# A change to a kernel

A Trainium2 kernel in raw Bass for eight cores. Each change is traced through the code before it is run; then its result is given, and at the end why.

## The inputs

From the reference program:

~~~python
kernel_name = 'mk_macaron_d1_jaxref_1024_a3c2a1'
def setup_inputs(seed: int = 0):
    np.random.seed(seed)
    _w = jnp.asarray
    def _L0_attn_setup():
        import jax, jax.numpy as jnp
        import numpy as np
        import math
        N_HEADS, D_HEAD, D_MODEL = (16, 64, 1024)
        B, S = (4, 2048)
        NEG_MASK = -100000.0
        key = jax.random.key(seed)
        ks = jax.random.split(key, 9)
        bound = math.sqrt(6.0 / (D_MODEL + D_HEAD))
        def w(k):
            return jax.random.uniform(k, (N_HEADS, D_MODEL, D_HEAD), jnp.float32, -bound, bound)
        return {'x': jax.random.normal(ks[0], (B, S, D_MODEL), jnp.float32), 'Q_w': w(ks[1]), 'Q_b': jnp.zeros((N_HEADS, D_HEAD), jnp.float32), 'K_w': w(ks[2]), 'K_b': jnp.zeros((N_HEADS, D_HEAD), jnp.float32), 'V_w': w(ks[3]), 'V_b': jnp.zeros((N_HEADS, D_HEAD), jnp.float32), 'O_w': jax.random.uniform(ks[4], (N_HEADS, D_HEAD, D_MODEL), jnp.float32, -bound, bound), 'O_b': jnp.zeros((D_MODEL,), jnp.float32)}
    _L0_attn_in = _L0_attn_setup()
    def _L0_ffn_setup():
        import jax, jax.numpy as jnp
        import numpy as np
        D_MODEL, D_FF, RANK = (1024, 4096, 256)
        B, S = (4, 4096)
        key = jax.random.key(seed)
        ks = jax.random.split(key, 7)
        return {'x': jax.random.normal(ks[0], (B, S, D_MODEL), dtype=jnp.float32), 'U1': jax.random.normal(ks[1], (D_MODEL, RANK), dtype=jnp.float32) * 0.02, 'V1': jax.random.normal(ks[2], (RANK, D_FF), dtype=jnp.float32) * 0.02, 'b1': jnp.zeros((D_FF,), dtype=jnp.float32), 'U2': jax.random.normal(ks[3], (D_FF, RANK), dtype=jnp.float32) * 0.02, 'V2': jax.random.normal(ks[4], (RANK, D_MODEL), dtype=jnp.float32) * 0.02, 'b2': jnp.zeros((D_MODEL,), dtype=jnp.float32)}
    _L0_ffn_in = _L0_ffn_setup()
    _d = {
        "L0_attn_x": _L0_attn_in["x"],
        "L0_attn_Q_w": _L0_attn_in["Q_w"],
        "L0_attn_Q_b": _L0_attn_in["Q_b"],
        "L0_attn_K_w": _L0_attn_in["K_w"],
        "L0_attn_K_b": _L0_attn_in["K_b"],
        "L0_attn_V_w": _L0_attn_in["V_w"],
        "L0_attn_V_b": _L0_attn_in["V_b"],
        "L0_attn_O_w": _L0_attn_in["O_w"],
        "L0_attn_O_b": _L0_attn_in["O_b"],
        "L0_ffn_U1": _L0_ffn_in["U1"],
        "L0_ffn_V1": _L0_ffn_in["V1"],
        "L0_ffn_b1": _L0_ffn_in["b1"],
        "L0_ffn_U2": _L0_ffn_in["U2"],
        "L0_ffn_V2": _L0_ffn_in["V2"],
        "L0_ffn_b2": _L0_ffn_in["b2"],
    }
    _x0 = _d["L0_attn_x"]
    _d["L0_attn_x"] = jax.random.normal(jax.random.fold_in(jax.random.key(seed), 1), (8, 2048, 1024), dtype=_x0.dtype)
    del _x0
    return _d
~~~

## The kernel

This version passes the check below. Parts that the changes do not touch are left out, as marked.

~~~python
import numpy as np
import ml_dtypes
import concourse.bass as bass
import concourse.mybir as mybir
from concourse.bass_utils import run_bass_kernel_spmd
F32 = mybir.dt.float32
BF16 = mybir.dt.bfloat16
AF = mybir.ActivationFunctionType
OP = mybir.AluOpType
AX = mybir.AxisListType
S = 2048
D = 1024
NM = D // 128
NP = 8
RK = 256
DF = 4096
NF = DF // 128
TC = 512
NCH = S // TC
EPS = 1e-5
KB = 1024
C_B1, C_B2, C_QB, C_KB, C_OB, NCOL = 0, 32, 40, 48, 56, 64
class Queue:
# ... lines 24 to 29 left out
    def need(self, *tokens):
        for t in tokens:
            if t is None:
                continue
            if isinstance(t, list):
                self.need(*t)
                continue
            sem, val = t
            if self.passed.get(id(sem), 0) >= val:
                continue
            self.passed[id(sem)] = val
            self.items.append(lambda e, sem=sem, val=val: e.wait_ge(sem, val))
    def do(self, fn):
        self.n += 1
        self.items.append(lambda e, fn=fn: fn(e).then_inc(self.sem, 1))
        return (self.sem, self.n)
    def run(self, fn):
        self.items.append(fn)
# ... lines 48 to 52 left out
class Landing:
# ... lines 54 to 56 left out
    def load(self, q, out, src):
        self.n += 16
        q.items.append(lambda e, out=out, src=src: e.dma_start(out, src).then_inc(self.sem, 16))
        return (self.sem, self.n)
def build_nc(debug=()):
# ... lines 62 to 74 left out
    d_vb = dram("vb", [1, D])
# ... lines 76 to 82 left out
    dbg = {n: dram("dbg_" + n, [NCH, 128, NM, TC], kind="ExternalOutput") for n in debug}
    PE, ACT, DVE, POOL, SP = (Queue(nc, n) for n in ("pe", "act", "dve", "pool", "sp"))
# ... lines 85 to 90 left out
    def at(name, shape, dt, off):
        return nc.alloc_sbuf_tensor_at(name, [128] + shape, dt, offset=off)
    R_X, R_YB, R_AT = region(64 * KB), region(32 * KB), region(32 * KB)
    R_V, R_QK, R_PT, R_W = region(24 * KB), region(24 * KB), region(8 * KB), region(16 * KB)
    R_SQ, R_RS, R_VAR = region(8 * KB), region(4 * KB), region(4 * KB)
    R_C = region(5 * KB)
    x = at("x", [NCH, NM, TC], F32, R_X)
    yb = at("yb", [NCH, NM, TC], BF16, R_YB)
    attn = at("attn", [NCH, NP, TC], BF16, R_AT)
    sq = at("sq", [NM, TC], BF16, R_SQ)
    rstd = at("rstd", [2, TC], F32, R_RS)
    var = at("var", [2, TC], F32, R_VAR)
    cbf = at("cb", [4, 128], BF16, R_C)
    sel = at("cfs", [2, 128], F32, R_C + KB)
    cols = at("cols", [NCOL], F32, R_C + 2 * KB)
    small = at("small", [32], F32, R_C + 2 * KB + 256)
    vbr = at("vbr", [256], F32, R_C + 3 * KB)
    ones = cbf[:, 0, :]
    blk2 = cbf[:, 1, :]
    mask = cbf[:, 2:4, :]
    epsc = small[:, 0:1]
    b2h = small[:, 1:9]
    nmax = small[:, 9:17]
    ucol = small[:, 17:21]
    nbias = small[:, 21:25]
    ps = nc.alloc_psum_tensor("ps", [128, 8, 512], F32)
    bank_free = {b: None for b in range(8)}
    ld_cb, ld_cf, ld_cols, ld_vb = (Landing(nc, n) for n in ("cb", "cf", "cols", "vb"))
    t_cb = ld_cb.load(SP, cbf[:, :, :], d_cb)
    ld_x = [[Landing(nc, f"x{c}{i}") for i in range(4)] for c in range(NCH)]
    t_x = [[None] * 4 for _ in range(NCH)]
    def load_x(c, i):
        t_x[c][i] = ld_x[c][i].load(SP, x[:, c, 2 * i:2 * i + 2, :], d_x[c, :, 2 * i:2 * i + 2, :])
    t_eps = POOL.do(lambda e: e.memset(epsc, EPS))
    def ln_cast(c, i, xb, x_ready, free=None):
        DVE.need(x_ready, free)
        return DVE.do(lambda e: e.tensor_copy(xb[:, 2 * i:2 * i + 2, :], x[:, c, 2 * i:2 * i + 2, :]))
    def ln_square(i, xb, ready, free, on_act=False):
        o, a = sq[:, 2 * i:2 * i + 2, :], xb[:, 2 * i:2 * i + 2, :]
        if on_act:
            ACT.need(ready, free)
            return ACT.do(lambda e: e.activation(o, a, AF.Square))
        POOL.need(ready, free)
        return POOL.do(lambda e: e.tensor_tensor(o, a, a, OP.mult))
    def ln_sum(b, tiles, ready):
        PE.need(bank_free[b])
        t = None
        for m in range(NM):
            PE.need(ready[m // 2])
            f = lambda e, m=m: e.matmul(ps[:, b, :], ones, tiles[:, m, :], start=(m == 0), stop=(m == NM - 1))
            if m < NM - 1:
                PE.run(f)
            else:
# ... lines 144 to 184 stand in the diff
        PE.need(F["t_pb"][c], F["t_v1"][fc // 4], F["t_gelu"].get(g - 3), bank_free[b])
        bank_free[b] = None
        PE.run(lambda e: e.matmul(ps[:, b, :], F["v1"][:, fc // 4, 0, 128 * (fc % 4):128 * (fc % 4 + 1)],
                                  F["pb"][:, c % 2, 0, :], start=True, stop=False))
        t = PE.do(lambda e: e.matmul(ps[:, b, :], F["v1"][:, fc // 4, 1, 128 * (fc % 4):128 * (fc % 4 + 1)],
                                     F["pb"][:, c % 2, 1, :], start=False, stop=True))
        if fc == NF - 1:
            F["pb_free"][c % 2] = t
        ACT.need(t, F["t_u2"].get(g - 4), t_cols)
        F["t_gelu"][g] = ACT.do(lambda e: e.activation(
            F["hb"][:, g % 4, :], ps[:, b, :], AF.Gelu_apprx_tanh, bias=cols[:, C_B1 + fc:C_B1 + fc + 1]))
    def ffn_u2(F, g):
        c, fc = divmod(g, NF)
        PE.need(F["t_gelu"][g], F["t_u2w"][fc // 4])
        t = None
        for m in range(2):
            if fc == 0:
                PE.need(bank_free[3 + m])
            f = lambda e, m=m: e.matmul(ps[:, 3 + m, :], F["u2"][:, fc, 128 * m:128 * (m + 1)],
                                        F["hb"][:, g % 4, :], start=(fc == 0), stop=(fc == NF - 1))
            if m == 0:
                PE.run(f)
# ... lines 207 to 209 left out
        if fc == NF - 1:
# ... lines 211 to 213 left out
            t1 = ACT.do(lambda e: e.activation(F["qm"][:, c % 2, 1, :], ps[:, 4, :], AF.Copy, scale=0.5))
# ... lines 215 to 227 left out
        bank_free[b] = t
        return t
    def new_ffn(**kw):
        F = dict(t_pb={}, t_gelu={}, t_u2={}, t_qm={}, pb_free=[None, None], qm_free=[None, None],
                 rstd0_free=None)
# ... lines 233 to 241 left out
    pb = at("pb", [2, 2, TC], BF16, R_QK + 4 * KB)
# ... lines 243 to 260 left out
    t1 = ln_sum(5, xb0, cast0)
    t2 = ln_sum(6, sq, sq0)
# ... lines 263 to 266 left out
        u1_cast.append(POOL.do(lambda e, i=i: e.tensor_copy(
            u1b[:, 4 * i:4 * i + 4, :].rearrange("p c r -> p (c r)"), stg[:, u1_st[i][0], :])))
# ... lines 269 to 286 left out
    bank_free[7] = t
    tk = u1_chunk(F1, 0, (5, 6), xb0, cast0)
# ... lines 289 to 310 left out
    t_yb = [None] * NCH
    L = {}
# ... lines 313 to 341 left out
    def f1_break(c):
# ... lines 343 to 347 left out
        if c + 1 < NCH:
            tk = u1_chunk(F1, c + 1, (6, 7), yb[:, c + 1], None)
# ... lines 350 to 353 left out
    def put(c, s, fn, *args):
        extra.setdefault(NF * c + s, []).append(lambda: fn(*args))
    for c in range(NCH):
# ... lines 357 to 373 left out
        if c + 1 < NCH:
            put(c, 2, f1_stat, c + 1, 5, 6)
        for m in range(8):
            put(c, 4 + (3 * m) // 2, ln2_tile, c - 1, m, vb[m % 3])
        put(c, 18, ln2_stat, c - 1, 7, 5)
        put(c, 21, f1_break, c)
        for m in range(8):
            put(c, 22 + m, ln2_scale, c - 1, m)
    for c in range(1, NCH - 1):
        for i in range(4):
            put(c - 1, 29 + i // 2, ln1_prep, c + 1, i)
        put(c - 1, 31, ln1_squares, c + 1)
    ld_sc = [Landing(nc, f"sc{i}") for i in range(4)]
    t_sc = []
    def keep_weights():
        SP.need(F1["t_v1"], F1["t_u2w"], F1["t_u1"], F1["t_v2"])
        t_sc.extend([ld_sc[0].load(SP, s_v1, v1b[:, :, :, :]), ld_sc[1].load(SP, s_u2, u2b[:, :, :]),
                     ld_sc[2].load(SP, s_u1, u1b[:, :, :]), ld_sc[3].load(SP, s_v2, v2b[:, :, :])])
    put(1, 4, keep_weights)
    V = [at(f"V{i}", [16, 2, 192], BF16, R_V + 12 * KB * i) for i in range(2)]
    QZ = [at(f"QZ{i}", [2, S], BF16, R_QK + 12 * KB * i) for i in range(2)]
    KM = [at(f"KM{i}", [S], BF16, R_QK + 12 * KB * i + 8 * KB) for i in range(2)]
    pt = at("pt", [4, 2, TC], BF16, R_PT)
    wqk = at("wqk", [2, NM, 128], BF16, R_W)
    wvb = at("wvb", [NM, 256], BF16, R_W + 4 * KB)
# ... lines 399 to 405 stand in the diff
    wq_free = [None, None]
    wv_free = [None]
    vslot_free = [None, None]
    t_V = {}
    t_QK = {}
    qk_free = [None, None]
    t_nb = {}
# ... lines 413 to 446 stand in the diff
            f = lambda e, k=k: e.matmul(ps[:, b, :], wqk[:, which, k, :], yb[:, ch, k, :],
                                        start=(k == 0), stop=(k == NM - 1))
            if k < NM - 1:
                PE.run(f)
                yield 1
            else:
                t = PE.do(f)
        if ch == NCH - 1:
            wq_free[which] = t
        n = nsq_n[0] % 4
        nsq_n[0] += 1
        nsq = nsq_b if p == 0 else nsq_a
        csl = slice(TC * ch, TC * (ch + 1))
        DVE.need(t, qk_free[s], t_cols)
        toks = []
        if which == 0:
            for h in range(2):
                r = slice(64 * h, 64 * h + 64)
                toks.append(DVE.do(lambda e, r=r, h=h: e.tensor_scalar(
                    QZ[s][r, h, csl], ps[r, b, :], cols[r, C_QB + p:C_QB + p + 1], None, OP.add)))
        else:
            toks.append(DVE.do(lambda e: e.tensor_scalar(
                KM[s][:, csl], ps[:, b, :], cols[:, C_KB + p:C_KB + p + 1], None, OP.add)))
        bank_free[b] = toks[-1]
        t_QK.setdefault(p, []).extend(toks)
        POOL.need(toks, nsq_free[n])
        if which == 0:
            for h in range(2):
                r = slice(64 * h, 64 * h + 64)
                POOL.need(POOL.drained())
                tn = POOL.do(lambda e, r=r, h=h: e.tensor_tensor(
                    nsq[r, n, :], QZ[s][r, h, csl], QZ[s][r, h, csl], OP.mult))
            POOL.need(tn)
        else:
            tn = POOL.do(lambda e: e.tensor_tensor(nsq[:, n, :], KM[s][:, csl], KM[s][:, csl], OP.mult))
        L["n", p, which, ch] = (n, tn)
        yield 1
# ... lines 484 to 490 stand in the diff
        DVE.need(t)
        j = 4 * which + ch
        t = DVE.do(lambda e: e.tensor_reduce(nmax[:, j:j + 1], ps[:, b, :], AX.X, OP.max))
        bank_free[b] = t
        L["m", p] = t
        yield 1
    def bound(p):
        DVE.need(L["m", p])
        t = DVE.do(lambda e: e.tensor_reduce(ucol[:, 0:2], nmax.rearrange("p (a b) -> p a b", a=2), AX.X, OP.max))
        DVE.need(t)
        t = DVE.do(lambda e: e.scalar_tensor_tensor(ucol[:, 2:3], ucol[:, 0:1], 1e-12, ucol[:, 1:2],
                                                    OP.max, OP.mult))
        DVE.need(t)
        t = DVE.do(lambda e: e.tensor_scalar(ucol[:, 2:3], ucol[:, 2:3], 1e-30, None, OP.max))
        ACT.need(t)
        t = ACT.do(lambda e: e.activation(ucol[:, 3:4], ucol[:, 2:3], AF.Ln))
# ... lines 507 to 513 stand in the diff
            if h == 0:
                PE.run(f)
            else:
                t = PE.do(f)
        DVE.need(t, L.get(("qkend", p - 2)))
        t = DVE.do(lambda e: e.tensor_copy(nbias[:, 2 * (p % 2):2 * (p % 2) + 2], ps[:, b, 0:2]))
# ... lines 520 to 548 stand in the diff
    def wqk_load(p, which):
# ... lines 550 to 565 stand in the diff
    def vb_load(gr):
        SP.need(L.get(("vbuse", gr - 1)))
        t_vb[0] = ld_vb.load(SP, vbr[:, :], d_vb[0:1, 256 * gr:256 * (gr + 1)].partition_broadcast(128))
    t_cf = ld_cf.load(SP, sel[:, :, :], d_cf)
    t_one, t_z = [], []
    def v_ones(i):
        POOL.need(st_free)
        t_one.append(POOL.do(lambda e: e.memset(V[i][:, :, :, 64:128], 1.0)))
    def q_zeros(i):
        for h in range(2):
            r = slice(64 - 64 * h, 128 - 64 * h)
            POOL.need(POOL.drained())
            t_z.append(POOL.do(lambda e, h=h, r=r: e.memset(QZ[i][r, h, :], 0.0)))
        POOL.need(POOL.drained())
    for w in range(2):
# ... lines 581 to 589 stand in the diff
        if g < NCH * NF:
            if g == 0:
                for fn in extra.pop(0, []):
                    fn()
            ffn_v1(F1, g)
        for fn in extra.pop(g, []):
            fn()
        if g >= 2:
            ffn_u2(F1, g - 2)
    assert not extra, extra.keys()
    vslot_free = [t_one, t_one]
    qk_free[1] = t_z[:2]
    POOL.need(F1["t_u2"][127], F1["t_gelu"][127])
    q_zeros(0)
    for m in range(NM):
        if m % 2 == 0:
            for w in range(2):
# ... lines 607 to 646 stand in the diff
    ORDER = [(0, 0), (1, 0), (0, 1), (1, 1), (2, 0), (2, 1), (3, 0), (3, 1)]
    ORDER7 = [(0, 0), (0, 1), (1, 0), (1, 1), (2, 0), (2, 1), (3, 0), (3, 1)]
    steps = []
    for p in range(NP):
        for it, (c, h) in enumerate(ORDER7 if p == NP - 1 else ORDER):
            n = 2 * c + 2
# ... lines 653 to 659 stand in the diff
        return max(0, 128 * (kt - 4 * c))
    def qk_step(i):
        p, c, h, r, n, it = steps[i]
        s = (p + 1) % 2
        lo = 256 if r == n - 1 else 0
        sl = i % 2
        PE.need(t_e.get(i - 2), t_QK[p])
        if i < 2:
            PE.need(bank_free[2 * sl], bank_free[2 * sl + 1])
        t = None
        for j in range(2):
            kt = 2 * r + j
            f = lambda e, j=j, kt=kt: e.matmul(
                ps[:, 2 * sl + j, lo:TC], KM[s][:, 128 * kt:128 * (kt + 1)],
                QZ[s][:, h, TC * c + lo:TC * (c + 1)], start=True, stop=True)
            if j == 0:
                PE.run(f)
# ... lines 677 to 679 left out
        ACT.need(t, t_av.get(i - 4), t_nb[p])
        if i < 4:
            ACT.need(t_sc)
# ... lines 683 to 691 left out
        if r == n - 1 and (i + 1 == len(steps) or steps[i + 1][0] != p):
            L["qkend", p] = t_e[i]
            qk_free[s] = t
    def av_step(i):
        p, c, h, r, n, it = steps[i]
        gr, pr = p // 2, p % 2
        b = 4 + it % 2
        if r == 0:
            PE.need(bank_free[b])
        PE.need(L["pt", i], [t_V[gr, 2 * r + j] for j in range(2)], t_one)
        t = None
        for j in range(2):
            kt = 2 * r + j
            lo = tile_cols(c, kt)
            f = lambda e, kt=kt, lo=lo, j=j: e.matmul(
                ps[:, b, lo:TC], V[gr % 2][:, kt, pr, 64 * h:64 * h + 128], pt[:, i % 4, j, lo:TC],
                start=(kt == 0), stop=(kt == 4 * c + 3), skip_group_check=True)
            if j == 0:
                PE.run(f)
            else:
                t = PE.do(f)
        t_av[i] = t
        if r < n - 1:
            return
# ... lines 716 to 782 stand in the diff
    u1c = at("u1c", [NM, RK], BF16, R_QK + 20 * KB)
    pb2 = at("pb2", [2, 2, TC], BF16, R_V + 8 * KB)
    v1c = at("v1c", [8, 2, 512], BF16, R_YB)
    u2c = at("u2c", [NF, RK], BF16, R_YB + 16 * KB)
    v2c = at("v2c", [2, D], BF16, R_V + 12 * KB)
    qm2 = at("qm2", [2, 2, TC], BF16, R_V + 16 * KB)
    hb2 = at("hb2", [4, TC], BF16, R_PT)
    ld_wo = [Landing(nc, f"wo{i}") for i in range(3)]
    F2 = new_ffn(u1=u1c, v1=v1c, u2=u2c, v2=v2c, hb=hb2, pb=pb2, qm=qm2)
    t_wo = [None] * NM
    t_x2 = [[None] * NM for _ in range(NCH)]
    wos_free = [None] * 3
    def wo_load(m):
        SP.need(wos_free[m % 3], vslot_free[0])
        L["wo", m] = ld_wo[m % 3].load(SP, wos[:, m % 3], d_wo[m])
    def wo_cast(m, q):
# ... lines 799 to 805 stand in the diff
            PE.need([t_at[k, c, h] for h in range(2)])
            f = lambda e, k=k: e.matmul(ps[:, b, :], wo[:, m, k, :], attn[:, c, k, :],
                                        start=(k == 0), stop=(k == NP - 1))
            if k < NP - 1:
                PE.run(f)
                yield 1
            else:
                t = PE.do(f)
        L["oend"] = t
        DVE.need(t, t_cols)
        t = DVE.do(lambda e: e.scalar_tensor_tensor(
            x[:, c, m, :], ps[:, b, :], cols[:, C_OB + m:C_OB + m + 1], x[:, c, m, :], OP.add, OP.add))
# ... lines 818 to 834 stand in the diff
            wo_load(m + 3)
    def ffn2_weights():
        SP.need(L["ybend"], t_sc)
        F2["t_v1"] = [ld_sc[0].load(SP, v1c[:, :, :, :], s_v1)] * 8
        F2["t_u2w"] = [ld_sc[1].load(SP, u2c[:, :, :], s_u2)] * 8
        SP.need(L["qk6"])
        F2["t_u1"] = ld_sc[2].load(SP, u1c[:, :, :], s_u1)
# ... lines 842 to 932 stand in the diff
    F2["t_v2"] = ld_sc[3].load(SP, v2c[:, :, :], s_v2)
    F2["qm_free"] = [[t_av[len(steps) - 1]], [t_av[len(steps) - 1]]]
    for b in range(4):
        bank_free[b] = t_e[len(steps) - 1 - (1 if (len(steps) - 1) % 2 != b // 2 else 0)]
    for g in range(-4, 0):
        F2["t_u2"][g] = t_av[len(steps) - 1]
# ... lines 939 to 945 stand in the diff
        SP.need(t)
        ld_out.load(SP, d_out[c, :, m, :], x[:, c, m, :])
    def f2_stat(c, b1, b2):
        a = ln_sum(b1, xb3[c % 2], L["c3", c])
        b = ln_sum(b2, sq, L["s3", c])
        L["sq3f"] = b
        L["v3", c] = ln_var(0, b1, a, b2, b, F2["rstd0_free"])
    def f2_break(c):
        t = ln_rstd(0, 1, L["v3", c + 1])
# ... lines 955 to 969 stand in the diff
        if g < NCH * NF:
            ffn_v1(F2, g)
        for fn in extra.pop(g, []):
            fn()
        if g >= 2:
            ffn_u2(F2, g - 2)
    assert not extra
    for m in range(NM):
        out_tile(3, m, (5, 6, 7)[m % 3])
    SP.need((ld_out.sem, ld_out.n))
    with nc.Block() as blk:
        blk.sync(SP.play)
# ... lines 982 to 984 left out
        blk.gpsimd(POOL.play)
    return nc
def host_inputs(inputs):
    f = lambda n: np.asarray(inputs["L0_" + n])
    x = f("attn_x")
    def proj(w):
        w = w.transpose(1, 0, 2).reshape(NM, 128, NP, 128)
# ... lines 992 to 1006 left out
    common = dict(
        u1=c(f("ffn_U1").reshape(2, 4, 128, RK).transpose(0, 2, 1, 3)),
# ... lines 1009 to 1024 left out
~~~

## The check

Each version is built for the chip and then run in the instruction-level simulator with its race detector on. The run must end, and the outputs must be finite and agree with the reference within bounds. A version can fail by a data race, a semaphore race, a deadlock, NaN or inf, wrong values, a read of memory that it has not written, or a refusal by the build. The simulator fills memory that was never written with NaN and refuses most reads of bytes that still belong to an earlier tile. The race detector takes semaphore waits and drains, with what follows from them, as order. Queue order serves between TensorE's matmuls and transposes, except in the row-tile case below; on another engine it does not order a compute instruction's write after an earlier compute instruction's read, whatever the distance. It also counts as data races, when nothing orders them, two engines on one PSUM bank and 32-partition quadrant, reads included; two matmuls from different row tiles of one tiling mode into one bank and quadrant; and two Pool instructions in which different Q7 cores both read or both write the same 16 partitions, the cores being counted from each operand's start partition. A wait on an engine's compute instruction covers its earlier compute instructions. Most reads of SBUF or PSUM bytes last written under another tensor's name are refused, padding included.

## Change 1, to the kernel above

~~~diff
--- before.py
+++ after.py
@@ -144,41 +144,42 @@
                 t = PE.do(f)
         return t
     def ln_var(slot, b1, t1, b2, t2, free):
+        return ln_var2(slot, b2, t2, ln_var1(slot, b1, t1, free))
+    def ln_var1(slot, b1, t1, free):
         ACT.need(t1, free)
-        ta = ACT.do(lambda e: e.activation(rstd[:, slot, :], ps[:, b1, :], AF.Square))
-        bank_free[b1] = ta
-        DVE.need(ta, t2)
-        td = DVE.do(lambda e: e.tensor_tensor(var[:, slot, :], ps[:, b2, :], rstd[:, slot, :], OP.subtract))
-        bank_free[b2] = td
-        return td
+        bank_free[b1] = ACT.do(lambda e: e.activation(rstd[:, slot, :], ps[:, b1, :], AF.Square))
+        return bank_free[b1]
+    def ln_var2(slot, b2, t2, t_sq):
+        DVE.need(t_sq, t2)
+        bank_free[b2] = DVE.do(lambda e: e.tensor_tensor(var[:, slot, :], ps[:, b2, :], rstd[:, slot, :], OP.subtract))
+        return bank_free[b2]
     def ln_rstd(lo, hi, ready):
         ACT.need(ready, t_eps)
         t = ACT.do(lambda e: e.activation(var[:, lo:hi, :], var[:, lo:hi, :], AF.Ln, bias=epsc))
         ACT.need(t)
         return ACT.do(lambda e: e.activation(rstd[:, lo:hi, :], var[:, lo:hi, :], AF.Exp, scale=-0.5))
+    def u1_half(F, c, m, b, xb, ready):
+        PE.need(bank_free[b], ready, F["t_u1"])
+        t = None
+        for k in range(NM):
+            f = lambda e, k=k: e.matmul(ps[:, b, :], F["u1"][:, k, 128 * m:128 * (m + 1)], xb[:, k, :],
+                                        start=(k == 0), stop=(k == NM - 1))
+            if k < NM - 1:
+                PE.run(f)
+            else:
+                t = PE.do(f)
+        return t
+    def u1_evict_half(F, c, m, b, tok, t_rstd):
+        DVE.need(tok, t_rstd, F["pb_free"][c % 2])
+        t = DVE.do(lambda e: e.tensor_tensor(F["pb"][:, c % 2, m, :], ps[:, b, :], rstd[:, 0, :], OP.mult))
+        bank_free[b] = t
+        F["t_pb"].setdefault(c, []).append(t)
+        F["rstd0_free"] = t
     def u1_chunk(F, c, banks, xb, ready):
-        toks = []
+        return [u1_half(F, c, m, banks[m], xb, ready) for m in range(2)]
+    def u1_evict(F, c, banks, toks, t_rstd):
         for m in range(2):
-            b = banks[m]
-            PE.need(bank_free[b], ready, F["t_u1"])
-            for k in range(NM):
-                f = lambda e, b=b, k=k, m=m: e.matmul(
-                    ps[:, b, :], F["u1"][:, k, 128 * m:128 * (m + 1)], xb[:, k, :],
-                    start=(k == 0), stop=(k == NM - 1))
-                if k < NM - 1:
-                    PE.run(f)
-                else:
-                    toks.append(PE.do(f))
-        return toks
-    def u1_evict(F, c, banks, toks, t_rstd):
-        out = []
-        for m in range(2):
-            DVE.need(toks[m], t_rstd, F["pb_free"][c % 2])
-            out.append(DVE.do(lambda e, m=m: e.tensor_tensor(
-                F["pb"][:, c % 2, m, :], ps[:, banks[m], :], rstd[:, 0, :], OP.mult)))
-            bank_free[banks[m]] = out[-1]
-        F["t_pb"][c] = out
-        F["rstd0_free"] = out[-1]
+            u1_evict_half(F, c, m, banks[m], toks[m], t_rstd)
     def ffn_v1(F, g):
         c, fc = divmod(g, NF)
         b = g % 3
@@ -399,7 +400,7 @@
     wst = at("wst", [2, NM, 128], F32, R_W + 8 * KB)
     nsq_a = at("nsq_a", [4, TC], BF16, R_SQ)
     nsq_b = at("nsq_b", [4, TC], BF16, R_PT)
-    LR = at("LR", [2, TC], F32, R_SQ + 4 * KB)
+    LR = [at("LR0", [TC], F32, R_RS + 2 * KB), at("LR1", [TC], F32, R_VAR + 2 * KB)]
     ld_w = [Landing(nc, f"w{i}") for i in range(2)]
     w_stage_free = [None, None]
     t_w = {}
@@ -413,34 +414,39 @@
     nsq_free = [t_sc] * 4
     nsq_n = [0]
     ab_n = [0]
-    def aux_bank():
+    def main_bank():
         ab_n[0] += 1
         return 6 + ab_n[0] % 2
+    def side_bank():
+        return 6 + (ab_n[0] + 1) % 2
     def w_load(i, src, free=None):
         SP.need(w_stage_free[i], free)
         return ld_w[i].load(SP, wst[:, i], src)
     def w_cast(i, t_ld, dst, free):
         POOL.need(t_ld, free)
         return POOL.do(lambda e: e.tensor_copy(dst, wst[:, i]))
-    def w_center(i, t_cast, dst):
-        b = aux_bank()
-        PE.need(t_cast, bank_free[b])
-        t = None
-        for k in range(NM):
-            f = lambda e, k=k: e.matmul(ps[:, b, 0:128], ones, dst[:, k, :], start=(k == 0), stop=(k == NM - 1))
-            if k < NM - 1:
-                PE.run(f)
-            else:
-                t = PE.do(f)
-        DVE.need(t)
-        t = DVE.do(lambda e: e.tensor_tensor(dst, wst[:, i], ps[:, b:b + 1, 0:128].broadcast_to([128, NM, 128]),
-                                             OP.subtract))
+    def w_center(pieces):
+        b = side_bank()
+        out = []
+        for n, (i, t_cast, dst) in enumerate(pieces):
+            PE.need(t_cast, bank_free[b])
+            for k in range(NM):
+                f = lambda e, k=k, n=n, dst=dst: e.matmul(ps[:, b, 128 * n:128 * n + 128], ones, dst[:, k, :],
+                                                          start=(k == 0), stop=(k == NM - 1))
+                if k < NM - 1:
+                    PE.run(f)
+                else:
+                    t = PE.do(f)
+            DVE.need(t)
+            t = DVE.do(lambda e, n=n, i=i, dst=dst: e.tensor_tensor(
+                dst, wst[:, i], ps[:, b:b + 1, 128 * n:128 * n + 128].broadcast_to([128, NM, 128]), OP.subtract))
+            w_stage_free[i] = t
+            out.append(t)
         bank_free[b] = t
-        w_stage_free[i] = t
-        return t
+        return out
     def qk_proj(p, which, ch):
         s = (p + 1) % 2
-        b = aux_bank()
+        b = main_bank()
         PE.need(t_w["qk"[which], p], t_yb[ch], bank_free[b])
         t = None
         for k in range(NM):
@@ -484,7 +490,7 @@
     def norm(p, which, ch):
         n, tn = L["n", p, which, ch]
         nsq = nsq_b if p == 0 else nsq_a
-        b = aux_bank()
+        b = side_bank()
         PE.need(tn, bank_free[b])
         t = PE.do(lambda e: e.matmul(ps[:, b, :], blk2, nsq[:, n, :], start=True, stop=True))
         nsq_free[n] = t
@@ -507,7 +513,7 @@
         ACT.need(t)
         L["u", p] = ACT.do(lambda e: e.activation(ucol[:, 3:4], ucol[:, 3:4], AF.Exp, scale=0.5))
     def bound_out(p):
-        b = aux_bank()
+        b = side_bank()
         PE.need(L["u", p], bank_free[b], t_cf)
         for h in range(2):
             f = lambda e, h=h: e.matmul(ps[:, b, h:h + 1], sel[:, h, :], ucol[:, 3:4], start=True, stop=True)
@@ -520,29 +526,31 @@
         bank_free[b] = t
         t_nb[p] = t
         yield 1
-    def v_proj(gr, kt):
-        b = aux_bank()
-        PE.need(t_w["v", gr], t_yb[kt // 4], bank_free[b])
-        t = None
-        for k in range(NM):
-            f = lambda e, k=k: e.matmul(ps[:, b, 0:256], yb[:, kt // 4, k, 128 * (kt % 4):128 * (kt % 4 + 1)],
-                                        wvb[:, k, :], start=(k == 0), stop=(k == NM - 1))
-            if k < NM - 1:
-                PE.run(f)
-                if k % 2:
-                    yield 1
-            else:
-                t = PE.do(f)
-        if kt == 15:
+    def v_proj(gr, kt0):
+        b = main_bank()
+        PE.need(t_w["v", gr], t_yb[kt0 // 4], bank_free[b])
+        for kt in (kt0, kt0 + 1):
+            o = 256 * (kt - kt0)
+            for k in range(NM):
+                f = lambda e, k=k, kt=kt, o=o: e.matmul(
+                    ps[:, b, o:o + 256], yb[:, kt // 4, k, 128 * (kt % 4):128 * (kt % 4 + 1)],
+                    wvb[:, k, :], start=(k == 0), stop=(k == NM - 1))
+                if k < NM - 1:
+                    PE.run(f)
+                    if k % 2:
+                        yield 1
+                else:
+                    t = PE.do(f)
+            DVE.need(t, vslot_free[gr % 2], t_vb[0])
+            dst = V[gr % 2][:, kt, :, :].rearrange("p a (h d) -> p a h d", h=3)[:, :, 0:3:2, :]
+            td = DVE.do(lambda e, o=o, dst=dst: e.tensor_tensor(
+                dst, ps[:, b, o:o + 256].rearrange("p (a h d) -> p a h d", a=2, h=2),
+                vbr[:, :].rearrange("p (a h d) -> p a h d", a=2, h=2), OP.add))
+            t_V[gr, kt] = td
+            yield 1
+        bank_free[b] = td
+        if kt0 == 14:
             wv_free[0] = t
-        DVE.need(t, vslot_free[gr % 2], t_vb[0])
-        dst = V[gr % 2][:, kt, :, :].rearrange("p a (h d) -> p a h d", h=3)[:, :, 0:3:2, :]
-        t = DVE.do(lambda e: e.tensor_tensor(
-            dst, ps[:, b, 0:256].rearrange("p (a h d) -> p a h d", a=2, h=2),
-            vbr[:, :].rearrange("p (a h d) -> p a h d", a=2, h=2), OP.add))
-        bank_free[b] = t
-        t_V[gr, kt] = t
-        yield 1
     def go(gen):
         for _ in gen:
             pass
@@ -550,16 +558,16 @@
         L["wl", p, which] = w_load(which, (d_wq if which == 0 else d_wk)[p])
     def wqk_cast(p, which):
         L["wc", p, which] = w_cast(which, L["wl", p, which], wqk[:, which], wq_free[which])
-    def wqk_center(p, which):
-        t_w["qk"[which], p] = w_center(which, L["wc", p, which], wqk[:, which])
+    def wqk_center(p):
+        t_w["q", p], t_w["k", p] = w_center([(w, L["wc", p, w], wqk[:, w]) for w in range(2)])
         yield 1
         yield 1
     def wv_load(gr, j):
         L["vl", gr, j] = w_load(j, d_wv[2 * gr + j])
     def wv_cast(gr, j):
         L["vc", gr, j] = w_cast(j, L["vl", gr, j], wvb[:, :, 128 * j:128 * (j + 1)], wv_free[0])
-    def wv_center(gr, j):
-        t_w.setdefault(("v", gr), []).append(w_center(j, L["vc", gr, j], wvb[:, :, 128 * j:128 * (j + 1)]))
+    def wv_center(gr):
+        t_w["v", gr] = w_center([(j, L["vc", gr, j], wvb[:, :, 128 * j:128 * (j + 1)]) for j in range(2)])
         yield 1
         yield 1
     t_vb = [None]
@@ -581,9 +589,9 @@
         put(3, 1, wqk_load, 0, w)
         put(1, 8 + 2 * w, v_ones, w)
         put(3, 2, wqk_cast, 0, w)
-        put(3, 24 + w, lambda w=w: go(wqk_center(0, w)))
         put(3, 26 + w, wv_load, 0, w)
         put(3, 26 + w, wv_cast, 0, w)
+    put(3, 24, lambda: go(wqk_center(0)))
     put(1, 12, q_zeros, 1)
     put(3, 1, vb_load, 0)
     for g in range(NCH * NF + 2):
@@ -607,40 +615,35 @@
                 if m // 2 < 2:
                     go(qk_proj(0, w, m // 2))
         ln2_tile(3, m, (5, 3, 4)[m % 3])
-    for j in range(2):
-        go(wv_center(0, j))
+    go(wv_center(0))
     for w in range(2):
         for ch in range(2):
             go(norm(0, w, ch))
-    for kt in range(4):
+    for kt in (0, 2):
         go(v_proj(0, kt))
     a = ln_sum(5, yb[:, 3], L["c2", 3])
-    for kt in range(4, 6):
-        go(v_proj(0, kt))
+    go(v_proj(0, 4))
     b = ln_sum(3, sq, L["s2", 3])
     L["xbf", 3] = a
     L["sqf"] = b
     L["v2", 3] = ln_var(1, 5, a, 3, b, L.get("rstd1_free"))
     L["r2", 3] = ln_rstd(1, 2, L["v2", 3])
-    for kt in range(6, 9):
-        go(v_proj(0, kt))
+    go(v_proj(0, 6))
     for w in range(2):
         go(qk_proj(0, w, 2))
     for m in range(NM):
         ln2_scale(3, m)
-    for kt in range(9, 12):
+    for kt in (8, 10):
         go(v_proj(0, kt))
     for w in range(2):
         go(norm(0, w, 2))
     for w in range(2):
         go(qk_proj(0, w, 3))
-    for kt in range(12, 14):
-        go(v_proj(0, kt))
+    go(v_proj(0, 12))
     for w in range(2):
         go(norm(0, w, 3))
     bound(0)
-    for kt in range(14, 16):
-        go(v_proj(0, kt))
+    go(v_proj(0, 14))
     L["vbuse", 0] = t_V[0, 15]
     go(bound_out(0))
     qk_free[0] = t_z[2:]
@@ -653,7 +656,8 @@
             for r in range(n):
                 steps.append((p, c, h, r, n, 8 * p + it))
     t_s, t_e, t_av = {}, {}, {}
-    LR_free = [L["sqf"], L["sqf"]]
+    LR_free = [L["rstd1_free"], L["rstd1_free"]]
+    later = {}
     t_at = {}
     LAG = 3
     def tile_cols(c, kt):
@@ -716,67 +720,82 @@
         vr, dr = slice(64 * h, 64 * h + 64), slice(64 - 64 * h, 128 - 64 * h)
         q = it % 2
         ACT.need(t, LR_free[q])
-        ta = ACT.do(lambda e: e.activation(LR[vr, q, :], ps[dr, b, :], AF.Ln))
-        ACT.need(ta)
-        ta = ACT.do(lambda e: e.activation(LR[vr, q, :], LR[vr, q, :], AF.Exp, scale=-1.0))
-        DVE.need(ta, t_sc)
-        td = DVE.do(lambda e: e.tensor_tensor(attn[vr, c, p, :], ps[vr, b, :], LR[vr, q, :], OP.mult))
-        bank_free[b] = td
-        LR_free[q] = td
-        t_at[p, c, h] = td
+        t_ln = ACT.do(lambda e: e.activation(LR[q][vr, :], ps[dr, b, :], AF.Ln))
+        tn = []
+        def invert():
+            ACT.need(t_ln)
+            tn.append(ACT.do(lambda e: e.activation(LR[q][vr, :], LR[q][vr, :], AF.Exp, scale=-1.0)))
+        def multiply():
+            DVE.need(tn, t_sc)
+            td = DVE.do(lambda e: e.tensor_tensor(attn[vr, c, p, :], ps[vr, b, :], LR[q][vr, :], OP.mult))
+            bank_free[b] = td
+            LR_free[q] = td
+            t_at[p, c, h] = td
+        later.setdefault(i + LAG + 1, []).append(invert)
+        later.setdefault(i + LAG + 2, []).append(multiply)
         if i + 1 == len(steps) or steps[i + 1][0] != p:
             if p % 2:
                 vslot_free[gr % 2] = [t]
     def window(p):
         gr = p // 2 + 1
+        new = p % 2 == 0 and gr < 4
+        more = p + 2 < NP
+        mains = [(lambda w=w, ch=ch: qk_proj(p + 1, w, ch)) for w in range(2) for ch in range(4)]
+        if gr < 4:
+            mains += [(lambda kt=kt: v_proj(gr, kt)) for kt in range(8 * (p % 2), 8 * (p % 2) + 8, 2)]
+        nm = [(lambda w=w, ch=ch: norm(p + 1, w, ch)) for w in range(2) for ch in range(4)]
+        def last_norm():
+            yield from nm[7]()
+            bound(p + 1)
+        side, after = {}, {}
+        for n, at_main in enumerate((1, 2, 4, 5, 6, 7, 8) if gr < 4 else (1, 2, 3, 4, 5, 6, 7)):
+            side[at_main] = nm[n]
+        if gr < 4:
+            side[9] = last_norm
+            side[10] = lambda: bound_out(p + 1)
+            if more:
+                side[11] = lambda: wqk_center(p + 2)
+        if new:
+            side[3] = lambda: wv_center(gr)
+            def new_v():
+                vb_load(gr)
+                for j in range(2):
+                    wv_load(gr, j)
+                    wv_cast(gr, j)
+            after[-1] = new_v
+        if more:
+            def w_next(w):
+                wqk_load(p + 2, w)
+                wqk_cast(p + 2, w)
+            after[4] = lambda: w_next(0)
+            after[8 if gr < 4 else 7] = lambda: w_next(1)
         if p == 0:
             for w in range(2):
                 wqk_load(1, w)
                 wqk_cast(1, w)
-            for w in range(2):
-                yield from wqk_center(1, w)
-        new = p % 2 == 0 and gr < 4
-        if new:
-            vb_load(gr)
-            for j in range(2):
-                wv_load(gr, j)
-                wv_cast(gr, j)
-        for w in range(2):
-            for ch in range(4):
-                yield from qk_proj(p + 1, w, ch)
-                if w == 1 or ch >= 1:
-                    yield from norm(p + 1, *((w, ch - 1) if ch else (w - 1, 3)))
-                if new and w == 0 and ch in (1, 2):
-                    yield from wv_center(gr, ch - 1)
-            if p + 2 < NP and w == 0 and not new:
-                wqk_load(p + 2, 0)
-                wqk_cast(p + 2, 0)
-        if p + 2 < NP:
-            if new:
-                wqk_load(p + 2, 0)
-                wqk_cast(p + 2, 0)
-            wqk_load(p + 2, 1)
-            wqk_cast(p + 2, 1)
-        kts = list(range(8)) if p % 2 == 0 else list(range(8, 16))
-        if gr > 3:
-            kts = []
-        for n, kt in enumerate(kts):
-            yield from v_proj(gr, kt)
-            if n == 0:
-                yield from norm(p + 1, 1, 3)
-                bound(p + 1)
-            if n == 2:
-                yield from bound_out(p + 1)
-        if not kts:
-            yield from norm(p + 1, 1, 3)
-            bound(p + 1)
+            yield 0
+            yield from wqk_center(1)
+        if -1 in after:
+            after[-1]()
+        for n, mk in enumerate(mains):
+            u = 0
+            for _ in mk():
+                yield 1
+                u += 1
+                if u == 4 and n in side:
+                    yield from side[n]()
+            if n in after:
+                after[n]()
+        if gr == 4:
+            yield 1
+            yield from last_norm()
+            yield 1
             yield 1
             yield from bound_out(p + 1)
-        elif kts[-1] == 15:
+            if more:
+                yield from wqk_center(p + 2)
+        elif p % 2:
             L["vbuse", gr] = t_V[gr, 15]
-        if p + 2 < NP:
-            for w in range(2):
-                yield from wqk_center(p + 2, w)
     wo = at("wo", [NM, NP, 128], BF16, R_W)
     wos = at("wos", [3, NP, 128], F32, R_V)
     xb3 = [at("xb3a", [NM, TC], BF16, R_QK + 12 * KB), at("xb3b", [NM, TC], BF16, R_V)]
@@ -799,7 +818,7 @@
         q.need(L["wo", m], wq_free, wv_free[0])
         wos_free[m % 3] = t_wo[m] = q.do(lambda e: e.tensor_copy(wo[:, m], wos[:, m % 3]))
     def o_proj(c, m, b=None):
-        b = aux_bank() if b is None else b
+        b = main_bank() if b is None else b
         PE.need(t_wo[m], bank_free[b])
         t = None
         for k in range(NP):
@@ -818,17 +837,13 @@
         bank_free[b] = t
         t_x2[c][m] = t
         yield 1
-    def ln3_prep(c, i):
+    def ln3_cast(c, i):
         if i == 0:
             L["c3", c], L["s3", c] = [], []
         t = ln_cast(c, i, xb3[c % 2], t_x2[c][2 * i:2 * i + 2], L.get(("xb3f", c % 2)))
         L["c3", c].append(t)
-        s = 2 * i
-        if c == 0:
-            s = 2 * (i % 2)
-        o, a = sq[:, s:s + 2, :], xb3[c % 2][:, 2 * i:2 * i + 2, :]
-        POOL.need(t, nsq_free, L.get("sq3f"))
-        L["s3", c].append(POOL.do(lambda e: e.tensor_tensor(o, a, a, OP.mult)))
+        L["s3", c].append(ln_square(i, xb3[c % 2], t, [nsq_free, L.get("sq3f")]))
+    ln3_prep = ln3_cast
     def wo_step(m):
         wo_cast(m, DVE)
         if m + 3 < NM:
@@ -842,91 +857,92 @@
     def window7():
         for m in range(NM):
             yield from o_proj(0, m)
-        ln3_prep(0, 0)
-        ln3_prep(0, 1)
+        for i in range(4):
+            ln3_prep(0, i)
         for m in range(2):
             yield from o_proj(1, m)
-        b2 = aux_bank()
-        PE.need(bank_free[b2])
-        for m in range(4):
-            PE.need(L["s3", 0][m // 2])
-            f = lambda e, m=m: e.matmul(ps[:, b2, :], ones, sq[:, m, :], start=(m == 0), stop=False)
-            if m < 3:
-                PE.run(f)
-            else:
-                L["sq3f"] = PE.do(f)
+        b1 = main_bank()
+        t1 = ln_sum(b1, xb3[0], L["c3", 0])
+        for m in range(NM):
             yield 1
-        ln3_prep(0, 2)
-        ln3_prep(0, 3)
-        b1 = aux_bank()
-        PE.need(bank_free[b1])
-        t1 = ln_sum(b1, xb3[0], L["c3", 0])
-        for m in range(4):
+        t1 = ln_var1(0, b1, t1, None)
+        for m in range(2, 4):
+            yield from o_proj(1, m)
+        b2 = main_bank()
+        t2 = ln_sum(b2, sq, L["s3", 0])
+        L["sq3f"] = t2
+        for m in range(NM):
             yield 1
-            yield 1
-        for m in range(4):
-            PE.need(L["s3", 0][2 + m // 2])
-            f = lambda e, m=m: e.matmul(ps[:, b2, :], ones, sq[:, m, :], start=False, stop=(m == 3))
-            if m < 3:
-                PE.run(f)
-            else:
-                t2 = PE.do(f)
-            yield 1
-        L["sq3f"] = t2
-        v = ln_var(0, b1, t1, b2, t2, None)
+        v = ln_var2(0, b2, t2, t1)
+        for m in range(4, 6):
+            yield from o_proj(1, m)
         L["r3", 0] = ln_rstd(0, 1, v)
-        for m in range(2, 5):
-            yield from o_proj(1, m)
-        bs = (aux_bank(), aux_bank())
-        tk = u1_chunk(F2, 0, bs, xb3[0], None)
-        for m in range(16):
-            yield 1
         F2["pb_free"][0] = wos_free
-        u1_evict(F2, 0, bs, tk, L["r3", 0])
+        tk = []
+        for m in range(2):
+            b = main_bank()
+            tk.append(u1_half(F2, 0, m, b, xb3[0], None))
+            for _ in range(NM):
+                yield 1
+            u1_evict_half(F2, 0, m, b, tk[m], L["r3", 0])
         L["xb3f", 0] = tk
-        for m in range(5, NM):
+        for m in range(6, NM):
             yield from o_proj(1, m)
         for m in range(NM):
             yield from o_proj(2, m)
-    win = None
+            if m in (1, 3, 5, 7):
+                ln3_cast(1, m // 2)
     hooks = {}
     for m, k in enumerate((0, 1, 2, 4, 6, 8, 10, 12)):
         hooks[7, k] = lambda m=m: wo_step(m)
     hooks[7, 14] = ffn2_weights
     hooks[6, 4] = lambda: [wo_load(m) for m in range(3)]
-    for i in range(len(steps) + LAG):
+    win, acc, want = None, 0, 0
+    def pull(upto):
+        nonlocal acc
+        while acc < upto:
+            got = next(win, None)
+            if got is None:
+                return
+            acc += got or 1
+    for i in range(len(steps) + LAG + 3):
         if i < len(steps):
             p, c, h, r, n, it = steps[i]
             k = i - 40 * p
             if k == 0:
                 if win is not None:
-                    for _ in win:
-                        pass
+                    pull(10 ** 6)
                 if p == NP - 1:
                     L["ybend"] = wq_free
                     L["qk6"] = qk_free[1]
                     L["xb3f", 0] = qk_free[1]
+                    L["xb3f", 1] = wos_free
                 win = window(p) if p < NP - 1 else window7()
-                acc = 0.0
+                acc = 0
             if (p, k) in hooks:
                 hooks[p, k]()
             qk_step(i)
-        if i >= LAG:
+            if p == 0:
+                want = (1 if k == 0 else 0 if k < 4 else (k - 3) * 115 / 36)
+            elif p < NP - 2:
+                want = (k + 1) * (96 + 9 + 2 + (2 if p % 2 == 0 else 0)) / 39.5
+            elif p == NP - 2:
+                want = (k + 1) * 78 / 39.5
+            else:
+                want = 0 if k < 9 else (k - 8) * 7.0
+        for fn in later.pop(i, []):
+            fn()
+        tight = False
+        if LAG <= i < len(steps) + LAG:
+            j = i - LAG
+            tight = steps[j][3] == 0 and j > 0 and steps[j - 1][4] == 2 and i < len(steps)
+        if tight:
+            pull(want)
+        if LAG <= i < len(steps) + LAG:
             av_step(i - LAG)
-        if i < len(steps):
-            if p < NP - 1:
-                units = (64 + 8 + 2 + 4 + (32 if p < 6 else 0) + (4 if p < 6 and p % 2 == 0 else 0)
-                         + (4 if p == 0 else 0))
-                want = units * (k + 1) / 39.0
-            else:
-                want = 0 if k < 9 else 1 + (k - 8) * 7.5
-            while acc < want:
-                got = next(win, None)
-                if got is None:
-                    break
-                acc += 1
-    for _ in win:
-        pass
+        if i < len(steps) and not tight:
+            pull(want)
+    pull(10 ** 6)
     ob = [6, 7, 0, 1, 2, 3]
     F2["t_v2"] = None
     SP.need(t_av[len(steps) - 1], t_at[7, 3, 1])
@@ -939,7 +955,6 @@
     F2["pb_free"][1] = wos_free
     for m in range(NM):
         go(o_proj(3, m, ob[m % 6]))
-    L["xb3f", 1] = wos_free
     ld_out = Landing(nc, "out")
     def out_tile(c, m, b):
         t = ffn_v2(F2, c, m, b)
@@ -955,15 +970,15 @@
         tk = u1_chunk(F2, c + 1, (6, 7), xb3[(c + 1) % 2], None)
         L["xb3f", (c + 1) % 2] = tk
         u1_evict(F2, c + 1, (6, 7), tk, t)
-    L["sq3f"] = [L["sq3f"], LR_free[0], LR_free[1]]
     extra = {}
     for c in range(NCH):
         if c >= 1:
             for m in range(8):
                 put(c, 4 + m, out_tile, c - 1, m, (7, 5, 6)[m % 3])
         if c + 1 < NCH:
-            for i in range(4):
-                put(c, (0 if c == 0 else 8) + 2 * i, ln3_prep, c + 1, i)
+            if c >= 1:
+                for i in range(4):
+                    put(c, 8 + 2 * i, ln3_prep, c + 1, i)
             put(c, 18, f2_stat, c + 1, 5, 6)
             put(c, 21, f2_break, c)
     for g in range(NCH * NF + 2):
~~~

### Trace

1. Hunks in the diff's order.
 - `ln_var` is split into `ln_var1` (ACT square into `rstd[:, slot]`) and `ln_var2` (DVE subtract into `var[:, slot]`). `u1_chunk` and `u1_evict` are split into halves.
 - `LR` moves from `R_SQ + 4 * KB` to two tensors, at `R_RS + 2 * KB` and `R_VAR + 2 * KB`.
 - `aux_bank` becomes `main_bank` (advances `ab_n`) and `side_bank` (the other of banks 6 and 7).
 - `w_center` takes a list of pieces, in one bank at columns `128 * n`.
 - `norm` and `bound_out` take the side bank.
 - `v_proj` takes two `kt` in one bank, at columns 0:256 and 256:512.
 - The prologue calls follow the new signatures.
 - `av_step` defers its Exp and multiply through `later`; `LR_free` starts at `L["rstd1_free"]`.
 - `window`, `window7`, the pacing and the ln3 schedule are rewritten. `xb3f` for chunk 1 moves earlier, and the `sq3f` override goes.

2. `ln_var` composed. `ln_var1` waits for `t1, free`, squares, and sets `bank_free[b1]`. `ln_var2` makes DVE wait for `t_sq, t2`. These are the old waits in the old order. `u1_evict_half` appends into `t_pb` and keeps `F["pb_free"]`, the rstd token and the bank release. Both splits preserve the waits.

3. `LR` space and names. `rstd` is [2, 512] F32, 4 KiB, so slot 1 begins at +2 KiB and LR0 covers exactly that slot; LR1 does the same in `var`. Are there reads of foreign bytes? The Ln writes `LR[q][vr, :]`, then the Exp and the multiply read the same rows under the same name. Later users (`ln_var2(0, ...)`, `ln_rstd(0, 1, ...)`) touch only slot 0. The first Ln waits on `L["rstd1_free"]`, whose final setter is left out; it is the release that `ln_var(1, ...)` already passes as `free` for that slot.

4. Deferred closures. `av_step(j)` runs at loop index j+3, `invert` at j+4, `multiply` at j+5. The next user of the same bank is item `it+2`. The shortest item between has n = 2, so that item's first `av_step` is step j+3, at index j+6. `bank_free[b]` is therefore already replaced. The last `later` key is len+LAG+1, inside `range(len(steps) + LAG + 3)`.
 For `o_proj(0, m)` in window7, `t_at[7, 0, 1]` comes from step k = 3 and is recorded at k = 8; `want` is 0 until k = 9. For `o_proj(1, 0)`, 64 units are spent only by k = 18, and its last token is recorded at k = 16. For `o_proj(2, 0)`, 160 units precede it, so it starts at k = 31, against k = 28. No key is missing.

5. `w_center`, by hand for two pieces. At its first call, `put(3, 24, lambda: go(wqk_center(0)))`, `ab_n` is 0, so `side_bank()` gives 7.
 - n = 0: `PE.need(t_cast, bank_free[b])`, eight matmuls into `ps[:, 7, 0:128]`, last token t. `DVE.need(t)`, then a DVE subtract that reads `ps[:, 7:8, 0:128]`.
 - n = 1: `PE.need(t_cast, bank_free[b])` again, but `bank_free[b] = t` stands after the loop. `bank_free[7]` is thus still the old token, which `need` skips as passed. Eight matmuls then write `ps[:, 7, 128:256]`.
 
 Question: does anything put the second group after the DVE read of the first?

6. Testing that. The only other token in that `PE.need` is `t_cast` of piece 1, a Pool cast from `wst[:, 1]`. `w_cast` waits for the load of slot 1 and `wq_free[1]`; `w_load(1, ...)` waits for `w_stage_free[1]`. None of these is the DVE subtract of piece 0, which sets `w_stage_free[0]`. The `go` call drains the generator at once, so no PE wait from elsewhere is queued between the groups.
 TensorE may therefore write bank 7, all four quadrants, while VectorE reads bank 7 in those quadrants. Disjoint columns do not help: the Trainium skill's page "PSUM — Partial Sum Buffer" states that a TensorE write against a VectorE access in one bank and quadrant collides whether or not the bytes coincide. The check counts that pair as a data race. The old code closed the gap: each call ended with `bank_free[b] = t` before the next took its bank.

7. `v_proj`, by hand for `kt0 = 0` in `for kt in (0, 2): go(v_proj(0, kt))`. The one `PE.need(t_w["v", gr], t_yb[kt0 // 4], bank_free[b])` stands ahead of the loop.
 - kt = 0: eight matmuls into `ps[:, b, 0:256]`; DVE waits t and reads `ps[:, b, 0:256]`.
 - kt = 1: eight matmuls into `ps[:, b, 256:512]`, with no `PE.need` at all before them. `bank_free[b] = td` comes after both.
 
 PE continues from its kt = 0 group straight into the same bank while the DVE add may be reading it. Middle trips (`kt0` = 8) and the last (`kt0` = 14) repeat the pattern. Inside a window, attention steps may put other waits between, but prologue calls have nothing between. This is the same fault a second time.

8. Could the value be harmed by the second group's start flag? `start=True` clears the bank's written bits, not data, and the first group is complete. Only the unordered access is at fault, not accumulation.

9. Main against side bank. A main holds bank 6 + `ab_n` % 2 and the side work takes the other. Each side generator runs to its end inside the main's fourth unit, and sets `bank_free` before the next main swaps banks. `norm`, `bound_out` and `qk_proj` each read the bank only after a full release. These are ordered.

10. Weight staging in `window`. `new_v` loads slots 0 and 1, `side[3]` centers them, and `after[4]` loads slot 0 behind `w_stage_free[0]`. `wq_free[0]` is set by the main at index 3, and `wq_free[1]` by index 7 ahead of `after[8]`. No cycle appears.

11. ln3 on the whole `sq`. Pool waits for `nsq_free` and `sq3f`. The norm tokens on PE are later than `L["sqf"]`, so writes to `sq[:, 4:8]` follow the old reads. `xb3[1]` shares bytes with `wos`; its cast waits on `wos_free`, whose eight casts are queued by k = 12, ahead of k = 31. This is sound.

12. Weighing. Steps 5 to 7 give an unordered pair, a PE write and a DVE read in one bank and quadrants. It is present on every schedule, first in `w_center` during F1's last chunk and again in `v_proj`. No other place tested fails. The forecast is a data race reported as a PSUM bank conflict.

Verdict before the run: it fails with a data race (chance of passing: 4 in 100).

### Result

The version failed with a data race.

~~~text
PsumBankConflict: PSUM bank conflict (core 0): DVE READ(ps) and the earlier PE WRITE(ps) both use PSUM bank 7, partitions 0-31, and nothing orders them: the earlier instruction is PE instruction #726 and engine DVE is only synchronized with PE instructions through #718.
Prior Instruction I-1240 :  PE Matmult out=[dt.float32@ps_set+3712:[[4096, 128], [1, 128]]] in=[dt.bfloat16@wqk_69_set+1920:[[2048, 128], [1, 128]], dt.bfloat16@cb_49_set:[[512, 128], [1, 128]]] start_tensor_calc=False stop_tensor_calc=True tile_size=(128, 128) tile_position=(0, 0)  update:S[q_pe]++1
Current Instruction I-7578 : DVE TensorTensor out=[dt.bfloat16@wqk_69_set:[[2048, 128], [1, 1024]]] in=[dt.float32@wst_71_set:[[2048, 128], [1, 1024]], dt.float32@ps_set+3584:[[4096, 128], [0, 8], [1, 128]]] op=AluOpType.subtract  update:S[q_dve]++1
~~~

## Trying a fix

Step 5 found this, and step 7 its twin in `v_proj`: offset 3712 = 7 * 512 + 128 is piece 1 of `w_center`, ending at PE #726; offset 3584 is piece 0's subtract, covered only through #718. All PE groups must precede both DVE reads.

~~~diff
--- before.py
+++ after.py
@@ -438,5 +438,6 @@
                 else:
                     t = PE.do(f)
-            DVE.need(t)
+        DVE.need(t)
+        for n, (i, t_cast, dst) in enumerate(pieces):
             t = DVE.do(lambda e, n=n, i=i, dst=dst: e.tensor_tensor(
                 dst, wst[:, i], ps[:, b:b + 1, 128 * n:128 * n + 128].broadcast_to([128, NM, 128]), OP.subtract))
@@ -542,5 +543,9 @@
                 else:
                     t = PE.do(f)
-            DVE.need(t, vslot_free[gr % 2], t_vb[0])
+            if kt == kt0:
+                yield 1
+        DVE.need(t, vslot_free[gr % 2], t_vb[0])
+        for kt in (kt0, kt0 + 1):
+            o = 256 * (kt - kt0)
             dst = V[gr % 2][:, kt, :, :].rearrange("p a (h d) -> p a h d", h=3)[:, :, 0:3:2, :]
             td = DVE.do(lambda e, o=o, dst=dst: e.tensor_tensor(
@@ -548,5 +553,5 @@
                 vbr[:, :].rearrange("p (a h d) -> p a h d", a=2, h=2), OP.add))
             t_V[gr, kt] = td
-            yield 1
+        yield 1
         bank_free[b] = td
         if kt0 == 14:
~~~

Each DVE read now waits for the last matmul of both groups, and the next user of the bank waits for the last read. The second start clears only written bits, as `bound_out` already does across two groups. `v_proj` still yields eight times. Both casts are queued before `w_center`, so no cycle arises. The main risk is a second fault in the rewritten windows or the moved `LR`, hidden by this early stop. Chance of passing: 73 in 100.

The patched version passed the check.

The run confirms that the two patched places together pass the check. The patched version was not run on a chip, and no run tested the `v_proj` hunk alone. The patch cures the fault. The cause's "must precede both DVE reads" is too strong: making the second group wait for the first group's reader would also order the pair.

## Why change 1 failed

The deciding rule is the check's own and that of the skill page "PSUM — Partial Sum Buffer": a TensorE write and a VectorE read in one bank and quadrant need an order between them, whatever their columns. Before the change each call of `w_center` or `v_proj` took its bank behind `bank_free[b]`, which the last reader had set.

A chip would be harmed when the two overlap: the page on PSUM gives `PSUM_COLLISION`, status 1004 and wrong reads (this kernel not run on a chip).

The trace in hindsight. Steps 5 and 6 decided it, and they hold: bank 7 was computed from `side_bank()` with `ab_n` 0, and the cast token orders nothing against the DVE read.

The failing run stopped before reporting step 7's second fault, in `v_proj`. The patched version does not have it, since both adds wait for both groups. Recounted and right: 64 and 160 units, k = 18 and k = 31, tokens at k = 8, 16 and 28. Step 3 leaned on the left-out setter of `L["rstd1_free"]`. Step 9's "Each side generator runs to its end inside the main's fourth unit" is too broad: in `window(6)`, where `gr == 4`, `last_norm` and `bound_out` run after the last main, and in `window(0)` `wqk_center(1)` runs before the first; no main of the window holds a bank at those points. The patched version keeps the code of steps 4, 9 and 11 and the window code of step 10, without complaint in the simulator.

To carry over. When a change packs two matmul groups into one PSUM bank with an eviction between them, check that the second group's first matmul waits for the first group's reader, or that all reads follow both groups; disjoint columns do not separate them.
